# A change to a kernel

A Trainium2 kernel in raw Bass. Each change is traced through the code before it is run; then its result is given, and at the end why.

## The inputs

From the reference program:

~~~python
kernel_name = 'mk_xattn_ffn_d1_seqx_r2_3bbf11'
~~~

The reference program's inputs, by name, type and shape:

~~~text
x: float32 [8, 512, 512]
ctx_1024: float32 [8, 512, 512]
mask_BxS2_bf1: bool [8, 512]
L0_xattn_Wq: float32 [512, 512]
L0_xattn_bq: float32 [512]
L0_xattn_Wk: float32 [512, 512]
L0_xattn_bk: float32 [512]
L0_xattn_Wv: float32 [512, 512]
L0_xattn_bv: float32 [512]
L0_xattn_Wo: float32 [512, 512]
L0_xattn_bo: float32 [512]
L0_ffn_Ws: float32 [512, 8]
L0_ffn_bs: float32 [8]
L0_ffn_W1: float32 [8, 512, 2048]
L0_ffn_b1: float32 [8, 2048]
L0_ffn_W2: float32 [8, 2048, 512]
L0_ffn_b2: float32 [8, 512]
~~~

## The kernel

This version passes the check below. Parts that the changes do not touch are left out, as marked.

~~~python
from contextlib import ExitStack
import concourse.bass as bass
from concourse import mybir
F32 = mybir.dt.float32
F32R = mybir.dt.float32r
BF16 = mybir.dt.bfloat16
F16 = mybir.dt.float16
I32 = mybir.dt.int32
U8 = mybir.dt.uint8
ALU = mybir.AluOpType
ACT = mybir.ActivationFunctionType
AX = mybir.AxisListType
P = 128
QUAD = 32
BANK = 512
MASKED = 2.0 ** 100
class Sem:
    def __init__(self, ctx, nc, name):
        self.sem = ctx.enter_context(nc.semaphore(name))
        self.count = 0
class Queues:
    def __init__(self):
        self.steps = {"pe": [], "act": [], "dve": [], "pool": [], "sp": []}
    def put(self, engine, waits, run, done=None, by=1):
        if done is not None:
            done.count += by
        self.steps[engine].append((list(waits), run, done, by))
        return None if done is None else (done, done.count)
    def emit(self, engine, handle):
        reached = {}
        for waits, run, done, by in self.steps[engine]:
            for sem, value in waits:
                if reached.get(id(sem), 0) < value:
                    handle.wait_ge(sem.sem, value)
                    reached[id(sem)] = value
            last = run(handle)
            if done is not None:
                last.then_inc(done.sem, by)
def attention_moe_kernel(nc, x, ctx_in, mask, Wq, bq, Wk, bk, Wv, bv, Wo, bo,
                         Ws, bs, W1, b1, W2, b2, out, hn_rows, mask_rows):
    B, S, D = x.shape
    SK = ctx_in.shape[1]
    E = Ws.shape[1]
    F = W1.shape[2]
    DH = QUAD
    H = D // DH
    N = B * S
    K = N // E
    DC = D // P
    TB = S // P
    KT = SK // P
    NT = N // P
    HG = P // DH
    GB = H // HG
    NG = B * GB
    SCALE = float(DH) ** -0.5
    EPS = 1e-5
    ROW = hn_rows.shape[1]
# ... lines 59 to 63 left out
    put = q.put
    with ExitStack() as top:
        def sem(name):
            return Sem(top, nc, name)
        def sb(scope, name, shape, dt=F32):
            return scope.enter_context(nc.sbuf_tensor(name, shape, dt))
        NGEN = 6
        ps_att = top.enter_context(nc.psum_tensor("ps_att", [P, BANK], F32))
        ps_den = top.enter_context(nc.psum_tensor("ps_den", [P, BANK], F32))
        ps_gen = [top.enter_context(nc.psum_tensor(f"ps_gen{i}", [P, BANK], F32)) for i in range(NGEN)]
        ident = sb(top, "ident", [P, P])
        probs = sb(top, "probs", [P, NT, E])
        s_const = sem("s_const")
        s_bias_in = sem("s_bias_in")
        put("pool", [], lambda e: e.memset(ident[:, :], 0.0), s_const)
        t_zero = (s_const, s_const.count)
        t_ident = put("pool", [t_zero], lambda e: e.affine_select(
            out=ident[:, :], in_=ident[:, :], compare_op=ALU.not_equal, fill=1.0, base=0,
            pattern=[[-1, P]], channel_multiplier=1), s_const)
        gen_free = [[] for _ in range(NGEN)]
        gen_order = list(range(NGEN))
        deferred = []
        def flush():
            while deferred:
                deferred.pop(0)()
        gen_open = set()
        gen_late = set()
        def take_bank():
            i = next(k for k in gen_order if k not in gen_open)
            gen_order.remove(i)
            gen_order.append(i)
            if i in gen_late:
                flush()
            waits, gen_free[i] = gen_free[i], []
            return i, waits
        s_gen = sem("s_gen")
        s_ev_act = sem("s_ev_act")
        s_ev_dve = sem("s_ev_dve")
        def raw(ap):
            return ap.bitcast(F32)
        def three(psum, pairs, e):
            n = len(pairs)
            for i, ((wh, wl), (mh, ml)) in enumerate(pairs):
                e.matmul(psum, lhsT=wh, rhs=mh, start=(i == 0), stop=False)
                e.matmul(psum, lhsT=wh, rhs=ml, start=False, stop=False)
                last = e.matmul(psum, lhsT=wl, rhs=mh, start=False, stop=(i == n - 1))
            return last
        NX = 4
        s_hn_store = [sem(f"s_hn_store{i}") for i in range(NX)]
        s_probs_store = sem("s_probs_store")
        s_x1_store = [sem(f"s_x1_store{i}") for i in range(NX)]
        t_x1_all, t_hn_all = [], []
        with ExitStack() as p1:
            w_hi = {w: sb(p1, f"w{w}_hi", [P, DC, D], F32R) for w in "qkvo"}
            w_lo = {w: sb(p1, f"w{w}_lo", [P, DC, D], F32R) for w in "qkvo"}
            ws_sb = sb(p1, "ws_sb", [P, DC, QUAD])
            bs_b = sb(p1, "bs_b", [P, E])
            bo_b = sb(p1, "bo_b", [P, D])
            ones = sb(p1, "ones", [P, QUAD])
            bias_cols = sb(p1, "bias_cols", [P, 3 * DC])
            half = sb(p1, "half", [P, 1])
            keep_scale = sb(p1, "keep_scale", [P, B])
            xT = [sb(p1, f"xT_{k}", [P, DC, S], F32R) for k in ("hi", "lo")]
            cT = [sb(p1, f"cT_{k}", [P, DC, SK], F32R) for k in ("hi", "lo")]
            qk = {(w, k): sb(p1, f"{w}T_{k}", [P, S], F32R) for w in "qk" for k in ("hi", "lo")}
            NST = 3
            kst = [sb(p1, f"kst{i}", [P, HG, SK], F32R) for i in range(NST)]
            qst = [sb(p1, f"qst{i}", [P, HG, S], F32R) for i in range(NST)]
            ROW_MASK, ROWS_MAX, ROWS_ALL = 3 * DH, 3 * DH + 1, 3 * DH + 3
            v_sb = sb(p1, "v_sb", [P, KT, D])
            NP_ = 6
            p_ring = [sb(p1, f"p_ring{i}", [P, S]) for i in range(NP_)]
            x_in = [sb(p1, f"x_in{i}", [P, D]) for i in range(NX)]
            maxes = sb(p1, "maxes", [P, HG * TB])
            nmax = [sb(p1, f"nmax_{k}", [HG * TB, P], F32R) for k in ("hi", "lo")]
            rden = sb(p1, "rden", [P, S])
            att_n = sb(p1, "att_n", [P, S])
            oT = [sb(p1, f"oT_{k}", [P, GB, S], F32R) for k in ("hi", "lo")]
            hnT = sb(p1, "hnT", [P, DC, P])
            stat = [sb(p1, f"stat{i}", [P, 6]) for i in range(2)]
            mv = [sb(p1, f"mv{i}", [P, 2]) for i in range(2)]
            rstd = [sb(p1, f"rstd{i}", [P, 1]) for i in range(2)]
            rt_max = sb(p1, "rt_max", [P, TB])
            rt_sum = sb(p1, "rt_sum", [P, TB])
            ones_b = hnT[0:B, 0, :]
            mask_u8 = hnT[0:B, 1, :].bitcast(U8)
            bias_rows = hnT[0:3 * DC, 2, :]
            mask_neg = rden[0:B, :]
            x_in_free = [[] for _ in range(NX)]
            s_x_in = [sem(f"s_x_in{i}") for i in range(NX)]
            x_turn = [0]
            t_xT_read, t_cT_read = [], []
            s_ln = sem("s_ln")
            s_rs = sem("s_rs")
            s_norm = sem("s_norm")
            ln_turn = [0]
            ln_free = [[], []]
            def layernorm(src, dst, t_src, dst_free, then):
                i = ln_turn[0] % 2
                ln_turn[0] += 1
                t = put("dve", t_src + ln_free[i], lambda e: e.bn_stats(stat[i][:, :], src), s_ln)
                t_mv = put("dve", [t], lambda e: e.bn_aggr(mv[i][:, :], stat[i][:, :]), s_ln)
                t = put("dve", [t_mv], lambda e: e.tensor_scalar(rstd[i][:, :], mv[i][:, 1:2], EPS, None, ALU.add), s_ln)
                t = put("pool", [t, t_ws0], lambda e: e.tensor_tensor(rstd[i][:, :], rstd[i][:, :], half[:, :], ALU.pow), s_rs)
                def normalise():
                    tn = put("dve", [t] + dst_free(), lambda e: e.tensor_scalar(
                        dst, src, mv[i][:, 0:1], rstd[i][:, 0:1], ALU.subtract, ALU.mult), s_norm)
                    ln_free[i] = [tn]
                    then(tn)
                return normalise
            def store_split(bank, dst, view, bias, t_full, waits, stored, lo_waits=()):
                if bias is None:
                    t_hi = put("act", [t_full] + waits, lambda e: e.activation(dst[0], view, ACT.Copy), s_ev_act)
                else:
                    t_hi = put("act", [t_full, t_bias] + waits, lambda e: e.activation(
                        dst[0], view, ACT.Identity, bias=bias), s_ev_act)
                def lo():
                    w = [t_full, t_hi, *lo_waits] + waits
                    if bias is None:
                        t_lo = put("dve", w, lambda e: e.tensor_tensor(dst[1], view, raw(dst[0]), ALU.subtract), s_ev_dve)
                    else:
                        t_lo = put("dve", w, lambda e: e.scalar_tensor_tensor(
                            dst[1], view, bias, raw(dst[0]), ALU.add, ALU.subtract), s_ev_dve)
                    gen_free[bank] = [t_hi, t_lo]
                    gen_late.discard(bank)
                    stored(t_hi, t_lo)
                gen_late.add(bank)
                deferred.append(lo)
            t_tr = {}
            loaded = {}
            s_first_in = [sem(f"s_first_in{i}") for i in range(NX)]
            def load_tile(kind, b, t):
                engine, sems = ("sp", s_first_in) if b == 0 else ("pool", s_x_in)
                slot = x_turn[0] % NX
                x_turn[0] += 1
                src = (x_tok if kind == "x" else ctx_tok)[(b * TB + t) * P:(b * TB + t + 1) * P, :]
                tk = put(engine, x_in_free[slot], lambda e: e.dma_start(x_in[slot][:, :], src), sems[slot], 16)
                loaded[kind, b, t] = (slot, tk)
            def normalise_tile(b, t):
                slot, tk = loaded["x", b, t]
                deferred.append(layernorm(x_in[slot][:, :], x_in[slot][:, :], [tk], lambda: [],
                                          lambda tn: loaded.update({("x", b, t): (slot, tn)})))
            def transpose_tile(kind, b, t):
                slot, tk = loaded[kind, b, t]
                dst = xT if kind == "x" else cT
                bank, free = take_bank()
                def run(e):
                    for c in range(DC):
                        last = e.transpose(ps_gen[bank][:, c * P:(c + 1) * P], x_in[slot][:, c * P:(c + 1) * P], ident[:, :])
                    return last
                tf = put("pe", free + [tk, t_ident], run, s_gen)
                x_in_free[slot] = [tf]
                view = ps_gen[bank][:, :].rearrange("p (c t) -> p c t", c=DC)
                cols = [d[:, :, t * P:(t + 1) * P] for d in dst]
                old = t_xT_read if kind == "x" else t_cT_read
                store_split(bank, cols, view, None, tf, list(old),
                            lambda t_hi, t_lo: t_tr.setdefault((kind, b), []).extend([t_hi, t_lo]))
            put("pool", [], lambda e: e.memset(ones[:, :], 1.0), s_const)
            put("pool", [], lambda e: e.memset(half[:, :], -0.5), s_const)
            for i in range(NST):
                put("pool", [(s_const, s_const.count)], lambda e, i=i: e.memset(raw(kst[i][ROW_MASK:P, :, :]), 1.0), s_const)
                put("pool", [(s_const, s_const.count)], lambda e, i=i: e.memset(raw(qst[i][ROW_MASK:P, :, :]), 1.0), s_const)
            t_const = (s_const, s_const.count)
            s_w_in = [sem(f"s_w_in{i}") for i in range(NP_)]
            s_w_hi, s_w_lo = sem("s_w_hi"), sem("s_w_lo")
            stage_free = [[] for _ in range(NP_)]
            t_w, staged = {}, [0]
            def split_weight(w, c, stage, t_in):
                t_hi = put("act", [t_in], lambda e: e.activation(w_hi[w][:, c, :], stage[:, :], ACT.Copy), s_w_hi)
                t_lo = put("dve", [t_in, t_hi], lambda e: e.tensor_tensor(
                    w_lo[w][:, c, :], stage[:, :], raw(w_hi[w][:, c, :]), ALU.subtract), s_w_lo)
                t_w[w] = [t_hi, t_lo]
                return [t_hi, t_lo]
            def load_weight(w, src):
                def chunk(c):
                    slot = staged[0] % NP_
                    staged[0] += 1
                    t_in = put("sp", stage_free[slot], lambda e: e.dma_start(
                        p_ring[slot][:, :], src[c * P:(c + 1) * P, :]), s_w_in[slot], 16)
                    def split():
                        stage_free[slot] = split_weight(w, c, p_ring[slot], t_in)
                    return split
                return [chunk(c) for c in range(DC)]
            def load_wo(c):
                slot = x_turn[0] % NX
                x_turn[0] += 1
                t_in = put("pool", x_in_free[slot], lambda e: e.dma_start(
                    x_in[slot][:, :], Wo[c * P:(c + 1) * P, :]), s_x_in[slot], 16)
                wo_steps.append(lambda: x_in_free.__setitem__(slot, split_weight("o", c, x_in[slot], t_in)))
            wo_steps = []
            for t in range(TB):
                load_tile("c", 0, t)
            wk_steps = load_weight("k", Wk)
            for t in range(TB):
                transpose_tile("c", 0, t)
                flush()
                wk_steps[t]()
            put("sp", [], lambda e: e.dma_start(ws_sb[:, :, 0:E], Ws.rearrange("(c p) n -> p c n", p=P)), s_bias_in, 16)
            put("sp", [], lambda e: e.dma_start(bs_b[:, :], bs.rearrange("(a n) -> a n", a=1).to_broadcast([P, E])), s_bias_in, 16)
            put("sp", [], lambda e: e.dma_start(bo_b[:, :], bo.rearrange("(a n) -> a n", a=1).to_broadcast([P, D])), s_bias_in, 16)
            for n, v in enumerate((bq, bk, bv)):
                put("sp", [], lambda e, n=n, v=v: e.dma_start(
                    bias_rows[n * DC:(n + 1) * DC, :], v.rearrange("(c p) -> c p", p=P)), s_bias_in, 16)
            put("sp", [], lambda e: e.dma_start(mask_u8, mask), s_bias_in, 16)
            t_bias_in = (s_bias_in, s_bias_in.count)
            for t in range(TB):
                load_tile("x", 0, t)
            t_ws0 = put("pool", [t_const], lambda e: e.memset(ws_sb[:, :, E:QUAD], 0.0), s_const)
            s_mask = sem("s_mask")
            t = put("dve", [t_bias_in], lambda e: e.tensor_scalar(
                mask_neg, mask_u8, 1.0, MASKED, ALU.subtract, ALU.mult), s_mask)
            s_mask_store = sem("s_mask_store")
            t_mask = put("sp", [t], lambda e: e.dma_start(raw(mask_rows), mask_neg), s_mask_store, 16)
            mask_any = sb(p1, "mask_any", [B, 1])
            mask_diag = sb(p1, "mask_diag", [B, B])
            s_any = sem("s_any")
            t_ones_b = put("dve", [], lambda e: e.memset(ones_b, SCALE), s_any)
            t_any = put("dve", [t_bias_in], lambda e: e.reduce_max(mask_any[:, :], mask_u8, AX.X), s_any)
            t_any = put("dve", [t_any, t_ident], lambda e: e.tensor_scalar(
                mask_diag[:, :], ident[0:B, 0:B], mask_any[:, 0:1], None, ALU.mult), s_any)
            bank, free = take_bank()
            t = put("pe", free + [t_any, t_ones_b], lambda e, bank=bank: e.matmul(
                ps_gen[bank][:, 0:B], lhsT=ones_b, rhs=mask_diag[:, :], start=True, stop=True), s_gen)
            t_keep = put("dve", [t], lambda e, bank=bank: e.tensor_copy(keep_scale[:, :], ps_gen[bank][:, 0:B]), s_ev_dve)
            gen_free[bank] = [t_keep]
            bank, free = take_bank()
            t = put("pe", free + [t_bias_in, t_ident], lambda e, bank=bank: e.transpose(
                ps_gen[bank][:, 0:3 * DC], bias_rows, ident[0:3 * DC, 0:3 * DC]), s_gen)
            t_bias = put("dve", [t], lambda e, bank=bank: e.tensor_copy(bias_cols[:, :], ps_gen[bank][:, 0:3 * DC]), s_ev_dve)
            gen_free[bank] = [t_bias]
            wq_steps = load_weight("q", Wq)
            for t in range(TB):
                normalise_tile(0, t)
                flush()
                transpose_tile("x", 0, t)
                wq_steps[t]()
            flush()
            v_free = []
            t_v = {}
            def project_v(b, t):
                bank, free = take_bank()
                cols = slice(t * P, (t + 1) * P)
                tf = put("pe", free + t_tr["c", b] + t_w["v"], lambda e: three(
                    ps_gen[bank][:, :], [((cT[0][:, c, cols], cT[1][:, c, cols]),
                                          (w_hi["v"][:, c, :], w_lo["v"][:, c, :])) for c in range(DC)], e), s_gen)
                t_cT_read[:] = [tf]
                tv = put("act", [tf] + v_free, lambda e: e.activation(v_sb[:, t, :], ps_gen[bank][:, :], ACT.Copy), s_ev_act)
                gen_free[bank] = [tv]
                t_v[b] = tv
            s_stack = [{w: sem(f"s_stack_{w}{i}") for w in "qk"} for i in range(NST)]
            s_mask_row = [sem(f"s_mask_row{i}") for i in range(NST)]
            mask_of, t_mask_row = [None] * NST, [None] * NST
            stack_free = [[] for _ in range(NST)]
            t_stack = {}
            qk_free = {(w, k): [] for w in "qk" for k in ("hi", "lo")}
            s_stack_lo = [{w: sem(f"s_stack_lo_{w}{i}") for w in "qk"} for i in range(NST)]
            def project_qk(w, g):
                b, c4 = divmod(g, GB)
                k = g % NST
                src = xT if w == "q" else cT
                dst = qst[k] if w == "q" else kst[k]
                cols = slice(c4 * P, (c4 + 1) * P)
                held = {}
                def begin():
                    held["bank"], free = take_bank()
                    gen_open.add(held["bank"])
                    return free
                def finish(tf):
                    bank = held["bank"]
                    gen_open.discard(bank)
                    gen_order.remove(bank)
                    gen_order.append(bank)
                    (t_xT_read if w == "q" else t_cT_read)[:] = [tf]
                    n = ("q", "k").index(w) * DC + c4
                    store_split(bank, [qk[w, "hi"][:, :], qk[w, "lo"][:, :]], ps_gen[bank][:, :],
                                bias_cols[:, n:n + 1], tf, qk_free[w, "hi"], stack, qk_free[w, "lo"])
                def stack(*parts):
                    order = ("hi", "lo", "hi") if w == "q" else ("hi", "hi", "lo")
                    sems = {"hi": s_stack[k][w], "lo": s_stack_lo[k][w]}
                    for part in ("hi", "lo"):
                        for h in range(HG):
                            for r in range(3):
                                if order[r] != part:
                                    continue
                                put("pool" if w == "k" else "sp", [parts[("hi", "lo").index(part)], t_const] + stack_free[k],
                                    lambda e, h=h, r=r, part=part: e.dma_start(
                                        raw(dst[r * DH:(r + 1) * DH, h, :]), raw(qk[w, part][h * DH:(h + 1) * DH, :])), sems[part], 16)
                    t_hi_out, t_lo_out = [(sm, sm.count) for sm in sems.values()]
                    qk_free[w, "hi"], qk_free[w, "lo"] = [t_hi_out, parts[1]], [t_lo_out]
                    if w == "k" and mask_of[k] != b:
                        mask_of[k] = b
                        src_m = raw(mask_rows[b:b + 1, :]).rearrange("p (a n) -> p a n", a=1).to_broadcast([1, HG, SK])
                        t_mask_row[k] = put("sp", [t_mask, t_const] + stack_free[k], lambda e: e.dma_start(
                            raw(kst[k][ROW_MASK:ROW_MASK + 1, :, :]), src_m), s_mask_row[k], 16)
                    if w == "k":
                        t_stack["mask", g] = t_mask_row[k]
                    t_stack[w, g] = [t_hi_out, t_lo_out]
                def part(i):
                    free = begin() if i == 0 else []
                    wh, wl = w_hi[w][:, i, cols], w_lo[w][:, i, cols]
                    mh, ml = src[0][:, i, :], src[1][:, i, :]
                    psum = ps_gen[held["bank"]][:, :]
                    def run(e):
                        e.matmul(psum, lhsT=wh, rhs=mh, start=(i == 0), stop=False)
                        e.matmul(psum, lhsT=wh, rhs=ml, start=False, stop=False)
                        return e.matmul(psum, lhsT=wl, rhs=mh, start=False, stop=(i == DC - 1))
                    tiles = t_tr["x" if w == "q" else "c", b]
                    assert len(tiles) == 2 * TB
                    waits = free + tiles + t_w[w] if i == 0 else []
                    tf = put("pe", waits, run, s_gen)
                    if i == DC - 1:
                        finish(tf)
                return [lambda i=i: part(i) for i in range(DC)]
            s_max = sem("s_max")
            s_maxrow = [sem(f"s_maxrow{i}") for i in range(NST)]
            t_maxrow = {}
            maxes_free, nmax_free = [], []
            last_max = [None]
            def row_max(g, h, t):
                bank, free = take_bank()
                ks, qs = kst[g % NST], qst[g % NST]
                tf = put("pe", free + t_stack["q", g] + t_stack["k", g] + [t_stack["mask", g]], lambda e: e.matmul(
                    ps_gen[bank][:, :], lhsT=qs[0:ROWS_MAX, h, t * P:(t + 1) * P], rhs=ks[0:ROWS_MAX, h, :],
                    start=True, stop=True), s_gen)
                col = h * TB + t
                tm = put("dve", [tf] + maxes_free, lambda e: e.reduce_max(maxes[:, col:col + 1], ps_gen[bank][:, :], AX.X), s_max)
                gen_free[bank] = [tm]
                last_max[0] = (tf, tm)
            def max_rows(g):
                tf, tm = last_max[0]
                bank, free = take_bank()
                tt = put("pe", free + [tm, t_ident], lambda e: e.transpose(
                    ps_gen[bank][0:HG * TB, 0:P], maxes[:, :], ident[:, :]), s_gen)
                maxes_free[:] = [tt]
                view = ps_gen[bank][0:HG * TB, 0:P]
                t_hi = put("act", [tt] + nmax_free, lambda e: e.activation(nmax[0][:, :], view, ACT.Copy, scale=-1.0), s_ev_act)
                def lo():
                    t_lo = put("dve", [tt, t_hi] + nmax_free, lambda e: e.scalar_tensor_tensor(
                        nmax[1][:, :], view, -1.0, raw(nmax[0][:, :]), ALU.mult, ALU.subtract), s_ev_dve)
                    gen_free[bank] = [t_hi, t_lo]
                    gen_late.discard(bank)
                    sm = s_maxrow[g % NST]
                    for r in range(2):
                        row = ROWS_MAX + r
                        dst = qst[g % NST][row:row + 1, :, :].rearrange("p h (t n) -> p (h t) n", n=P)
                        put("pool", [t_hi, t_lo, tf], lambda e, r=r, dst=dst: e.dma_start(raw(dst), raw(nmax[r][:, :])), sm, 16)
                    nmax_free[:] = [(sm, sm.count)]
                    t_maxrow[g] = (sm, sm.count)
                gen_late.add(bank)
                deferred.append(lo)
            s_st, s_exp, s_av = sem("s_st"), sem("s_exp"), sem("s_av")
            p_free = [[] for _ in range(NP_)]
            p_slot = {}
            sc_turn = [0]
            def scores(g, kt, h):
                ks, qs = kst[g % NST], qst[g % NST]
                slot = sc_turn[0] % NP_
                bank, free = take_bank()
# ... lines 422 to 425 left out
                if kt == KT - 1:
                    stack_free[g % NST] = [ts]
                b = g // GB
                te = put("act", [ts, t_keep] + p_free[slot], lambda e: e.activation(
# ... lines 430 to 437 left out
            soon = []
            nrm_free = [t_mask, t_bias, t_keep]
            def attend(g, kt, psum):
                b, c4 = divmod(g, GB)
                slots = [p_slot[g, kt, h] for h in range(HG)]
                def run(e):
                    for h in range(HG):
                        w = v_sb[:, kt, (c4 * HG + h) * DH:(c4 * HG + h + 1) * DH] if psum is ps_att else ones[:, :]
                        last = e.matmul(psum[h * DH:(h + 1) * DH, :], lhsT=w, rhs=p_ring[slots[h][0]][:, :],
                                        start=(kt == 0), stop=(kt == KT - 1))
                    return last
                ta = put("pe", [s[1] for s in slots] + [t_v[b], t_const] + (list(att_free) if kt == 0 else []), run, s_av)
                for s in slots:
                    p_free[s[0]] = [ta]
# ... lines 452 to 461 left out
                def quarter(n):
                    c = slice(n * P, (n + 1) * P)
                    t = put("dve", [tc], lambda e: e.reciprocal(rden[:, c], rden[:, c]), s_rd)
                    tr[:] = [t]
                def divide():
                    tr[:] = [put("dve", [ta] + tr, lambda e: e.tensor_tensor(att_n[:, :], att_n[:, :], rden[:, :], ALU.mult), s_rd)]
                def split_output():
                    tn = tr[0]
                    bias = bias_cols[:, 2 * DC + c4:2 * DC + c4 + 1]
                    free = list(oT_free)
                    th = put("act", [tn, t_bias] + free, lambda e: e.activation(
                        oT[0][:, c4, :], att_n[:, :], ACT.Identity, bias=bias), s_oh)
                    def lo():
                        tl = put("dve", [tn, th] + free, lambda e: e.scalar_tensor_tensor(
                            oT[1][:, c4, :], att_n[:, :], bias, raw(oT[0][:, c4, :]), ALU.add, ALU.subtract), s_ol)
                        nrm_free[:] = [th, tl]
                        t_oT[b, c4] = [th, tl]
                    deferred.append(lo)
# ... lines 480 to 483 left out
            def normalise_x1(b, t):
                x1_normal.pop(b * TB + t)()
            def load_residual(b, t):
                rows = slice((b * TB + t) * P, (b * TB + t + 1) * P)
                xs = x_turn[0] % NX
                x_turn[0] += 1
                tr = put("pool", x_in_free[xs], lambda e: e.dma_start(x_in[xs][:, :], x_tok[rows, :]), s_x_in[xs], 16)
                residual[b, t] = (xs, tr)
            def add_bias(b, t):
                xs, tr = residual[b, t]
                tr = put("pool", [tr, t_bias_in], lambda e: e.tensor_tensor(x_in[xs][:, :], x_in[xs][:, :], bo_b[:, :], ALU.add), s_x1)
                residual[b, t] = (xs, tr)
# ... lines 496 to 502 left out
                def run(e):
                    for c in chunks:
                        oh, ol = oT[0][:, c, cols], oT[1][:, c, cols]
                        wh, wl = w_hi["o"][:, c, :], w_lo["o"][:, c, :]
                        e.matmul(ps_gen[bank][:, :], lhsT=oh, rhs=wh, start=(c == 0), stop=False)
                        e.matmul(ps_gen[bank][:, :], lhsT=oh, rhs=wl, start=False, stop=False)
                        last = e.matmul(ps_gen[bank][:, :], lhsT=ol, rhs=wh, start=False, stop=(c == GB - 1))
                    return last
                return put("pe", free + t_oT[b, chunks[-1]] + t_w["o"], run, s_gen)
            def output_tile(b, t, chunks=tuple(range(GB))):
# ... lines 513 to 522 left out
                gen_free[bank] = [t1]
                ts = put("sp", [t1], lambda e: e.dma_start(out_tok[rows, :], x1[:, :]), s_x1_store[xs], 16)
                def store_row(th):
                    tsh = put("sp", [th], lambda e: e.dma_start(hn_rows[rows, 0:D], x1[:, :]), s_hn_store[xs], 16)
                    t_hn[n] = (xs, th, tsh)
                x1_normal[n] = layernorm(x1[:, :], x1[:, :], [t1], lambda: [ts], store_row)
# ... lines 529 to 531 left out
            def hnT_of(n):
                return hnT if n < NT - TB else v_sb[:, n - (NT - TB), :].rearrange("p (c t) -> p c t", c=DC)
            def route_tile(b, t):
                n = b * TB + t
                slot, th, tsh = t_hn[n]
                bank, free = take_bank()
                def run(e):
                    for c in range(DC):
                        last = e.transpose(ps_gen[bank][:, c * P:(c + 1) * P], x_in[slot][:, c * P:(c + 1) * P], ident[:, :])
                    return last
                tf = put("pe", free + [th], run, s_gen)
                x_in_free[slot] = [tf, tsh]
                own = hnT_of(n)
                tc = put("act", [tf] + (hnT_free if own is hnT else v_free), lambda e: e.activation(
                    own[:, :, :], ps_gen[bank][:, :].rearrange("p (c t) -> p c t", c=DC), ACT.Copy), s_ev_act)
                gen_free[bank] = [tc]
                held_hnT[n] = tc
            def logits_tile(b, t):
# ... lines 550 to 552 left out
                def run(e):
                    for c in range(DC):
                        last = e.matmul(ps_gen[bank][c * QUAD:(c + 1) * QUAD, 0:P], lhsT=ws_sb[:, c, :], rhs=own[:, c, :],
                                        start=True, stop=True)
                    return last
                tf = put("pe", free + [held_hnT[n], t_bias_in, t_ws0], run, s_gen)
                lgT = own[:, 0, :]
                held_lg[n] = put("act", [tf], lambda e: e.activation(
                    lgT, ps_gen[bank][:, 0:P], ACT.Copy), s_ev_act)
                gen_free[bank] = [held_lg[n]]
            def logits_back(b, t):
                n = b * TB + t
                bank, free = take_bank()
                tf = put("pe", free + [held_lg[n]], lambda e: e.transpose(ps_gen[bank][:, 0:P], hnT_of(n)[:, 0, :], ident[:, :]), s_gen)
                hnT_free[:] = [tf]
                parts = ps_gen[bank][:, 0:P].rearrange("p (c w) -> p w c", w=QUAD)[:, 0:E, :]
                ts = put("dve", [tf], lambda e: e.reduce_sum(probs[:, n, :], parts, AX.X), s_ev_dve)
                gen_free[bank] = [ts]
                tl = put("dve", [ts], lambda e: e.tensor_tensor(probs[:, n, :], probs[:, n, :], bs_b[:, :], ALU.add), s_lg)
                if t == TB - 1:
                    softmax_rows(b, tl)
            def softmax_rows(b, t):
                v = probs[:, b * TB:(b + 1) * TB, :]
                def wide(a):
                    return a[:, :].rearrange("p (t a) -> p t a", a=1).to_broadcast([P, TB, E])
# ... lines 578 to 582 left out
                t = put("dve", [t], lambda e: e.tensor_tensor(v, v, wide(rt_sum), ALU.mult), s_lg)
                rows = hn_rows[b * S:(b + 1) * S, D:D + E].rearrange("(t p) e -> p t e", p=P)
                put("sp", [t], lambda e: e.dma_start(rows, v), s_probs_store, 16)
                return t
            GAPS = 5 * KT
            places = []
            def place(a, b, steps):
                for k, step in enumerate(steps):
                    places.append((a + (b - a) * (k + 0.5) / len(steps), step))
            def each(f, *args):
                return [lambda t=t: f(*args, t) for t in range(TB)]
            for i in range(2, NG):
                k_at, q_at = {2: ((0.0, 0.13), (0.3, 0.45)), 0: ((0.0, 0.14), (0.26, 0.42))}.get(i % GB, ((0.03, 0.22), (0.23, 0.42)))
                place(i - 2 + k_at[0], i - 2 + k_at[1], project_qk("k", i))
                place(i - 2 + q_at[0], i - 2 + q_at[1], project_qk("q", i))
            for i in range(1, NG):
                place(i - 1 + (0.0 if i % GB == 0 else -0.1), i - 1 + 0.66, [lambda h=h, t=t, i=i: row_max(i, h, t) for h in range(HG) for t in range(TB)])
                place(i - 1 + 0.71, i - 1 + 0.74, [lambda i=i: max_rows(i)])
            for b in range(B):
                i = b * GB
                place(i + 0.13, i + 0.28, each(project_v, b))
                if b > 0:
                    place(i - 3 - 0.1, i - 3 + 0.22, each(load_tile, "c", b))
                    place(i - 3 + 0.5, i - 3 + 0.9, each(transpose_tile, "c", b))
                    place(i - 3 + 0.6, i - 3 + 0.95, each(load_tile, "x", b))
                    place(i - 3 + 0.75, i - 2 + 0.12, each(normalise_tile, b))
                    place(i - 2, i - 2 + 0.24, each(transpose_tile, "x", b))
            for b in range(B - 1):
                at = (b + 1) * GB + 0.5
                for step, shift in ((load_residual, -0.24), (add_bias, -0.12), (output_tile, 0.0), (normalise_x1, 0.14), (route_tile, 0.2),
                                    (logits_tile, 0.25), (logits_back, 0.3)):
                    place(at + shift, at + shift + 0.52, each(step, b))
            place(0.0, 0.3, [lambda c=c: load_wo(c) for c in range(DC)])
            place(0.4, 0.85, [lambda c=c: wo_steps[c]() for c in range(DC)])
            places.sort(key=lambda p: p[0])
            for step in project_qk("k", 0) + project_qk("q", 0) + project_qk("k", 1) + project_qk("q", 1) :
                step()
                flush()
            wv_steps = load_weight("v", Wv)
            for h in range(HG):
                for t in range(TB):
                    row_max(0, h, t)
                wv_steps[h]()
            max_rows(0)
            flush()
            def fill(time):
                flush()
                if soon:
                    soon.pop(0)()
                while places and places[0][0] < time:
                    places.pop(0)[1]()
            for i in range(NG):
                for kt in range(KT):
                    before = (i, kt - 1) if kt else (i - 1, KT - 1)
                    time = [i + (5 * kt + n) / GAPS for n in range(1, 6)]
                    scores(i, kt, 0)
# ... lines 639 to 649 left out
                    fill(time[4])
                flush()
            flush()
            for t in range(TB):
                load_residual(B - 1, t)
# ... lines 655 to 660 left out
            while soon:
                soon.pop(0)()
            flush()
            for t in range(TB):
                output_tile(B - 1, t, (GB - 1,))
# ... lines 666 to 669 left out
            for f in (logits_tile, logits_back):
                for t in range(TB):
                    f(B - 1, t)
            t_probs = (s_lg, s_lg.count)
            t_x1_all = [(s, s.count) for s in s_x1_store]
            t_hn_all = [(s, s.count) for s in (*s_hn_store, s_probs_store)]
            t_part1 = [(s, s.count) for s in (s_gen, s_st, s_av, s_ev_act, s_ev_dve, s_exp, s_oh, s_ol, s_nrm, s_rd,
                                              s_norm, s_hnT, s_lg, s_x1)] + t_x1_all + t_hn_all
        FB = 2 * P
        NPIECE = F // FB
        NF = F // P
        TT = K // P
        with ExitStack() as p3:
            NR, NS = 3, 3
            idx = sb(p3, "idx", [P, E, TT], I32)
            w1_raw = [sb(p3, f"w1_raw{i}", [P, DC, FB]) for i in range(NR)]
            w2_raw = [sb(p3, f"w2_raw{i}", [P, 2, D]) for i in range(NR)]
            w1s = [[sb(p3, f"w1_{k}{i}", [P, DC, FB], F32R) for k in ("hi", "lo")] for i in range(NS)]
            w2s = [[sb(p3, f"w2_{k}{i}", [P, 2, D], F32R) for k in ("hi", "lo")] for i in range(NS)]
            rows = [sb(p3, f"rows{i}", [P, ROW]) for i in range(2 * TT)]
            b1_raw = sb(p3, "b1_raw", [P, P])
            b1_cols = sb(p3, "b1_cols", [P, P])
# ... lines 692 to 698 left out
            def load_piece(n):
                ex, j = pieces[n]
                r = n % NR
                w1v = W1[ex, :, j * FB:(j + 1) * FB].rearrange("(c p) f -> p c f", p=P)
                w2v = W2[ex, j * FB:(j + 1) * FB, :].rearrange("(c p) d -> p c d", p=P)
                ta = put("sp", raw_free[r], lambda e: e.dma_start(w1_raw[r][:, :, :], w1v), s_w1_in[r], 16)
                tb = put("sp", raw_free[r], lambda e: e.dma_start(w2_raw[r][:, :, :], w2v), s_w2_in[r], 16)
                t_in[n] = (ta, tb)
            def split_early(n):
                got = []
                for k, (rw, sp_) in enumerate(((w1_raw[n], w1s[n]), (w2_raw[n], w2s[n]))):
                    th = put("act", [t_in[n][k]] + t_part1, lambda e, rw=rw, sp_=sp_: e.activation(
                        sp_[0][:, :, :], rw[:, :, :], ACT.Copy), s_split_act)
                    tl = put("pool", [th], lambda e, rw=rw, sp_=sp_: e.tensor_tensor(
                        sp_[1][:, :, :], rw[:, :, :], raw(sp_[0][:, :, :]), ALU.subtract), s_split_pool)
                    got.append(tl)
                raw_free[n] = [tl]
                t_sp[n] = got
            def split_piece(n):
                r, s = n % NR, n % NS
                got = []
                for k, (rw, sp_) in enumerate(((w1_raw[r], w1s[s]), (w2_raw[r], w2s[s]))):
                    th = put("dve", [t_in[n][k]] + split_free[s][k], lambda e, rw=rw, sp_=sp_: e.tensor_copy(
                        sp_[0][:, :, :], rw[:, :, :]), s_split)
                    tl = put("dve", [th], lambda e, rw=rw, sp_=sp_: e.tensor_tensor(
                        sp_[1][:, :, :], rw[:, :, :], raw(sp_[0][:, :, :]), ALU.subtract), s_split)
                    got.append(tl)
                raw_free[r] = [tl]
                t_sp[n] = got
# ... lines 728 to 730 left out
            HALF = E // 2
            A_N, B_N = QUAD, K // QUAD
            TOK0 = N // 2
            STEP_BITS = 2
            SHIFTS = range(30 - STEP_BITS, -1, -STEP_BITS)
            NCAND = 1 << STEP_BITS
# ... lines 737 to 740 left out
            same = sb(p2, "same", [P, P])
# ... lines 742 to 765 left out
            def dve(waits, run):
                return put("dve", waits, run, s_sel)
            def pool(waits, run):
                return put("pool", waits, run, s_c2)
            t = pool(t_part1, lambda e: e.iota(tok[:, :].rearrange("p (t e) -> p t e", e=E), pattern=[[P, NT], [0, E]], base=-TOK0,
                                               channel_multiplier=1, allow_small_or_imprecise_dtypes=True))
# ... lines 772 to 788 left out
            def run(e):
                for r in range(2):
                    last = e.transpose(ps_gen[bank][:, r * P:(r + 1) * P],
                                       probs[:, r * 16:(r + 1) * 16, :].rearrange("p t e -> p (t e)"), ident[:, :])
                return last
# ... lines 794 to 811 left out
            def run(e):
                for n in range(NT):
                    last = e.matmul(ps_den[:, 0:E], lhsT=ones_h[:, :], rhs=marks[:, n, 0, :], start=(n == 0), stop=(n == NT - 1))
                return last
            t_above = put("pe", [t_marks, t_c2], run, s_tot2)
            def run(e):
                e.matmul(ps_att[:, :], lhsT=tri[:, :], rhs=marks[:, :, :, :].rearrange("p t m e -> p (t m e)"), start=True, stop=False)
                for n in range(NT - 1):
                    last = e.matmul(ps_att[:, (n + 1) * 2 * E:], lhsT=ones_h[:, :],
                                    rhs=marks[:, n:n + 1, :, :].rearrange("p t m e -> p t (m e)").to_broadcast([P, NT - 1 - n, 2 * E]),
                                    start=False, stop=(n == NT - 2))
                return last
# ... lines 824 to 843 left out
                def run(e, hf=hf, psum=psum):
                    for n in range(NT):
                        c = slice(n * E + hf * HALF, n * E + (hf + 1) * HALF)
                        last = e.matmul(psum[:, 0:HALF * B_N], lhsT=hot_a[:, c, :].rearrange("p e a -> p (e a)"),
                                        rhs=hot_b[:, :, c].rearrange("p b e -> p e b"), start=(n == 0), stop=(n == NT - 1))
                    return last
# ... lines 850 to 858 left out
            hT = [[sb(p3, f"hT_{k}{i}", [P, DC, K], F32R) for k in ("hi", "lo")] for i in range(2)]
            gel = [sb(p3, f"gel{i}", [P, K]) for i in range(2)]
            gel_s = [[sb(p3, f"gel_{k}{i}", [P, K], F32R) for k in ("hi", "lo")] for i in range(2)]
# ... lines 862 to 879 left out
            def gather(ex):
                for tt in range(TT):
                    slot = (ex % 2) * TT + tt
                    t_rows[ex, tt] = put("pool", rows_free[slot] + [t_idx[ex]] + t_hn_all, lambda e, slot=slot, tt=tt: e.indirect_dma_start(
                        rows[slot][:, :], None, hn_rows[:, :], bass.IndirectOffsetOnAxis(ap=idx[:, ex, tt:tt + 1], axis=0)), s_rows[slot], 16)
# ... lines 885 to 890 left out
                def run(e):
                    for c in range(DC):
                        last = e.transpose(psum[:, c * P:(c + 1) * P], rows[slot][:, c * P:(c + 1) * P], ident[:, :])
                    return last
# ... lines 895 to 928 left out
                def run(e, tiles=range(TT)):
                    for tt in tiles:
                        c = slice(tt * P, (tt + 1) * P)
                        gh, gl = gel_s[k][0][:, c], gel_s[k][1][:, c]
                        wh, wl = w[0][:, j % 2, :], w[1][:, j % 2, :]
                        e.matmul(ps_y[tt], lhsT=gh, rhs=wh, start=(j == 0), stop=False)
                        e.matmul(ps_y[tt], lhsT=gh, rhs=wl, start=False, stop=False)
                        last = e.matmul(ps_y[tt], lhsT=gl, rhs=wh, start=False, stop=(j == NF - 1))
                    return last
# ... lines 938 to 949 left out
            def load_b2(ex):
                k = ex % 2
                t_b2[ex] = put("sp", b2_free[k] + t_part2 + t_part1, lambda e: e.dma_start(
                    b2_b[k][:, :], b2[ex:ex + 1, :].to_broadcast([P, D])), s_b2[k], 16)
# ... lines 954 to 1002 left out
            def _(e):
                q.emit("sp", e)
            @block.gpsimd
            def _(e):
                q.emit("pool", e)
            @block.scalar
            def _(e):
                q.emit("act", e)
            @block.vector
            def _(e):
                q.emit("dve", e)
            @block.tensor
            def _(e):
                q.emit("pe", e)
_INS = ['x', 'ctx_1024', 'mask_BxS2_bf1', 'L0_xattn_Wq', 'L0_xattn_bq', 'L0_xattn_Wk', 'L0_xattn_bk', 'L0_xattn_Wv',
        'L0_xattn_bv', 'L0_xattn_Wo', 'L0_xattn_bo', 'L0_ffn_Ws', 'L0_ffn_bs', 'L0_ffn_W1', 'L0_ffn_b1', 'L0_ffn_W2',
        'L0_ffn_b2']
def kernel(**inputs):
# ... lines 1021 to 1025 left out
    for name in _INS:
        a = np.ascontiguousarray(inputs[name])
        arrays[f"in_{name}"] = a
        args.append(nc.dram_tensor(f"in_{name}", a.shape, mybir.dt.from_np(a.dtype), kind="ExternalInput").ap())
    b, s, d = inputs['x'].shape
    e = inputs['L0_ffn_Ws'].shape[1]
    out = nc.dram_tensor("out_x", (b, s, d), F32, kind="ExternalOutput").ap()
    hn_rows = nc.dram_tensor("hn_rows", (b * s, d + e), F32, kind="Internal").ap()
    mask_rows = nc.dram_tensor("mask_rows", inputs['mask_BxS2_bf1'].shape, F32R, kind="Internal").ap()
# ... lines 1035 to 1038 left out
~~~

## The check

Each version is built for the chip and then run in the instruction-level simulator with its race detector on. The run must end, and the outputs must be finite and agree with the reference within bounds. A version can fail by a data race, a semaphore race, a deadlock, NaN or inf, wrong values, a read of memory that it has not written, or a refusal by the build. The simulator fills memory that was never written with NaN and refuses most reads of bytes that still belong to an earlier tile.

## Change 1, to the kernel above

~~~diff
--- before.py
+++ after.py
@@ -164,7 +164,7 @@
                 t = put("dve", t_src + ln_free[i], lambda e: e.bn_stats(stat[i][:, :], src), s_ln)
                 t_mv = put("dve", [t], lambda e: e.bn_aggr(mv[i][:, :], stat[i][:, :]), s_ln)
                 t = put("dve", [t_mv], lambda e: e.tensor_scalar(rstd[i][:, :], mv[i][:, 1:2], EPS, None, ALU.add), s_ln)
-                t = put("pool", [t, t_ws0], lambda e: e.tensor_tensor(rstd[i][:, :], rstd[i][:, :], half[:, :], ALU.pow), s_rs)
+                t = put("pool", [t, t_const], lambda e: e.tensor_tensor(rstd[i][:, :], rstd[i][:, :], half[:, :], ALU.pow), s_rs)
                 def normalise():
                     tn = put("dve", [t] + dst_free(), lambda e: e.tensor_scalar(
                         dst, src, mv[i][:, 0:1], rstd[i][:, 0:1], ALU.subtract, ALU.mult), s_norm)
@@ -191,13 +191,18 @@
                 deferred.append(lo)
             t_tr = {}
             loaded = {}
-            s_first_in = [sem(f"s_first_in{i}") for i in range(NX)]
+            s_first_in = {kind: [sem(f"s_first_{kind}{i}") for i in range(TB)] for kind in "xc"}
+            def tile_in(kind, b, slot):
+                return v_sb[:, slot, :] if (kind, b) == ("c", 0) else x_in[slot][:, :]
             def load_tile(kind, b, t):
-                engine, sems = ("sp", s_first_in) if b == 0 else ("pool", s_x_in)
-                slot = x_turn[0] % NX
-                x_turn[0] += 1
                 src = (x_tok if kind == "x" else ctx_tok)[(b * TB + t) * P:(b * TB + t + 1) * P, :]
-                tk = put(engine, x_in_free[slot], lambda e: e.dma_start(x_in[slot][:, :], src), sems[slot], 16)
+                if b == 0:
+                    slot = t
+                    tk = put("sp", [], lambda e: e.dma_start(tile_in(kind, b, slot), src), s_first_in[kind][t], 16)
+                else:
+                    slot = x_turn[0] % NX
+                    x_turn[0] += 1
+                    tk = put("pool", x_in_free[slot], lambda e: e.dma_start(x_in[slot][:, :], src), s_x_in[slot], 16)
                 loaded[kind, b, t] = (slot, tk)
             def normalise_tile(b, t):
                 slot, tk = loaded["x", b, t]
@@ -207,12 +212,14 @@
                 slot, tk = loaded[kind, b, t]
                 dst = xT if kind == "x" else cT
                 bank, free = take_bank()
+                tile = tile_in(kind, b, slot)
                 def run(e):
                     for c in range(DC):
-                        last = e.transpose(ps_gen[bank][:, c * P:(c + 1) * P], x_in[slot][:, c * P:(c + 1) * P], ident[:, :])
+                        last = e.transpose(ps_gen[bank][:, c * P:(c + 1) * P], tile[:, c * P:(c + 1) * P], ident[:, :])
                     return last
                 tf = put("pe", free + [tk, t_ident], run, s_gen)
-                x_in_free[slot] = [tf]
+                if (kind, b) != ("c", 0):
+                    x_in_free[slot] = [tf]
                 view = ps_gen[bank][:, :].rearrange("p (c t) -> p c t", c=DC)
                 cols = [d[:, :, t * P:(t + 1) * P] for d in dst]
                 old = t_xT_read if kind == "x" else t_cT_read
@@ -220,9 +227,6 @@
                             lambda t_hi, t_lo: t_tr.setdefault((kind, b), []).extend([t_hi, t_lo]))
             put("pool", [], lambda e: e.memset(ones[:, :], 1.0), s_const)
             put("pool", [], lambda e: e.memset(half[:, :], -0.5), s_const)
-            for i in range(NST):
-                put("pool", [(s_const, s_const.count)], lambda e, i=i: e.memset(raw(kst[i][ROW_MASK:P, :, :]), 1.0), s_const)
-                put("pool", [(s_const, s_const.count)], lambda e, i=i: e.memset(raw(qst[i][ROW_MASK:P, :, :]), 1.0), s_const)
             t_const = (s_const, s_const.count)
             s_w_in = [sem(f"s_w_in{i}") for i in range(NP_)]
             s_w_hi, s_w_lo = sem("s_w_hi"), sem("s_w_lo")
@@ -251,13 +255,20 @@
                     x_in[slot][:, :], Wo[c * P:(c + 1) * P, :]), s_x_in[slot], 16)
                 wo_steps.append(lambda: x_in_free.__setitem__(slot, split_weight("o", c, x_in[slot], t_in)))
             wo_steps = []
+            for kind in "xc":
+                for t in range(TB):
+                    load_tile(kind, 0, t)
             for t in range(TB):
-                load_tile("c", 0, t)
-            wk_steps = load_weight("k", Wk)
-            for t in range(TB):
+                normalise_tile(0, t)
                 transpose_tile("c", 0, t)
                 flush()
-                wk_steps[t]()
+                transpose_tile("x", 0, t)
+            flush()
+            t_ones_rows = {}
+            def ones_rows(i):
+                for rows in (kst[i], qst[i]):
+                    t_ones_rows[i] = put("pool", [t_const], lambda e, rows=rows: e.memset(raw(rows[ROW_MASK:P, :, :]), 1.0), s_const)
+            ones_rows(0)
             put("sp", [], lambda e: e.dma_start(ws_sb[:, :, 0:E], Ws.rearrange("(c p) n -> p c n", p=P)), s_bias_in, 16)
             put("sp", [], lambda e: e.dma_start(bs_b[:, :], bs.rearrange("(a n) -> a n", a=1).to_broadcast([P, E])), s_bias_in, 16)
             put("sp", [], lambda e: e.dma_start(bo_b[:, :], bo.rearrange("(a n) -> a n", a=1).to_broadcast([P, D])), s_bias_in, 16)
@@ -266,8 +277,7 @@
                     bias_rows[n * DC:(n + 1) * DC, :], v.rearrange("(c p) -> c p", p=P)), s_bias_in, 16)
             put("sp", [], lambda e: e.dma_start(mask_u8, mask), s_bias_in, 16)
             t_bias_in = (s_bias_in, s_bias_in.count)
-            for t in range(TB):
-                load_tile("x", 0, t)
+            wk_steps, wq_steps = load_weight("k", Wk), load_weight("q", Wq)
             t_ws0 = put("pool", [t_const], lambda e: e.memset(ws_sb[:, :, E:QUAD], 0.0), s_const)
             s_mask = sem("s_mask")
             t = put("dve", [t_bias_in], lambda e: e.tensor_scalar(
@@ -291,13 +301,8 @@
                 ps_gen[bank][:, 0:3 * DC], bias_rows, ident[0:3 * DC, 0:3 * DC]), s_gen)
             t_bias = put("dve", [t], lambda e, bank=bank: e.tensor_copy(bias_cols[:, :], ps_gen[bank][:, 0:3 * DC]), s_ev_dve)
             gen_free[bank] = [t_bias]
-            wq_steps = load_weight("q", Wq)
-            for t in range(TB):
-                normalise_tile(0, t)
-                flush()
-                transpose_tile("x", 0, t)
-                wq_steps[t]()
-            flush()
+            for step in wk_steps + wq_steps:
+                step()
             v_free = []
             t_v = {}
             def project_v(b, t):
@@ -345,7 +350,7 @@
                             for r in range(3):
                                 if order[r] != part:
                                     continue
-                                put("pool" if w == "k" else "sp", [parts[("hi", "lo").index(part)], t_const] + stack_free[k],
+                                put("pool" if w == "k" else "sp", [parts[("hi", "lo").index(part)], t_ones_rows[k]] + stack_free[k],
                                     lambda e, h=h, r=r, part=part: e.dma_start(
                                         raw(dst[r * DH:(r + 1) * DH, h, :]), raw(qk[w, part][h * DH:(h + 1) * DH, :])), sems[part], 16)
                     t_hi_out, t_lo_out = [(sm, sm.count) for sm in sems.values()]
@@ -353,7 +358,7 @@
                     if w == "k" and mask_of[k] != b:
                         mask_of[k] = b
                         src_m = raw(mask_rows[b:b + 1, :]).rearrange("p (a n) -> p a n", a=1).to_broadcast([1, HG, SK])
-                        t_mask_row[k] = put("sp", [t_mask, t_const] + stack_free[k], lambda e: e.dma_start(
+                        t_mask_row[k] = put("sp", [t_mask, t_ones_rows[k]] + stack_free[k], lambda e: e.dma_start(
                             raw(kst[k][ROW_MASK:ROW_MASK + 1, :, :]), src_m), s_mask_row[k], 16)
                     if w == "k":
                         t_stack["mask", g] = t_mask_row[k]
@@ -615,7 +620,7 @@
             place(0.0, 0.3, [lambda c=c: load_wo(c) for c in range(DC)])
             place(0.4, 0.85, [lambda c=c: wo_steps[c]() for c in range(DC)])
             places.sort(key=lambda p: p[0])
-            for step in project_qk("k", 0) + project_qk("q", 0) + project_qk("k", 1) + project_qk("q", 1) :
+            for step in project_qk("k", 0) + project_qk("q", 0) + [lambda: ones_rows(1), lambda: ones_rows(2)] + project_qk("k", 1) + project_qk("q", 1) :
                 step()
                 flush()
             wv_steps = load_weight("v", Wv)
~~~

### Trace

**Step 1. The hunks in order.**
- `layernorm`: the pool `pow` waits on `t_const` instead of `t_ws0`. It touches `half` and `rstd`.
- `load_tile`: `s_first_in` becomes a dict of two lists of TB semaphores. The ctx tiles of batch 0 go to `v_sb[:, slot, :]`, the x tiles of batch 0 to `x_in[t]`, and `x_turn` does not move for b = 0.
- `transpose_tile`: it reads `tile` from `tile_in`; `x_in_free` is not set for ctx batch 0.
- The memsets of `kst`/`qst` rows 96 to 127 are removed from before `t_const`, which now names a smaller count.
- Start-up loop: all eight loads come first, then normalise, ctx transpose and x transpose per t. `ones_rows(i)` is new, and `ones_rows(0)` is issued here.
- `load_tile("x", 0, t)` is replaced by `wk_steps, wq_steps = load_weight("k", Wk), load_weight("q", Wq)`.
- The later x loop is replaced by `for step in wk_steps + wq_steps: step()`.
- `stack`: the stack DMAs and the mask-row DMA wait on `t_ones_rows[k]`.
- Prologue: `ones_rows(1)` and `ones_rows(2)` are placed between the projections of groups 0 and 1.

**Step 2. Sizes.** The view `"p (c t) -> p c t", c=DC` of a 512-column bank must match a `P`-wide column slice, so DC = 4 and D = 512. `row_max` fills a bank with SK columns, so SK is 512 and KT = 4. The transposes and `v_sb[:, slot, :]` with slots 0 to 3 then fit with TB = 4. The constants `NP_ = 6`, `NX = 4` and `NST = 3` are printed and unchanged.

**Step 3. Does `t_const` cover `half`?** `s_const` counts ident memset 1, affine_select 2, `ones` 3, `half` 4. `t_const` is (s_const, 4). The memset of `half` is put just before, and `layernorm` is first called after `t_const` is assigned. `pow` reads `half` after count 4. Later increments (`ones_rows`, `t_ws0`) all wait on `t_const` themselves, so none can stand in for the first four. The old name `t_ws0` would now have been undefined at the call. This hunk holds.

**Step 4. Do the batch-0 tiles land and stay?** x tile t goes into `x_in[t]` on `s_first_in["x"][t]`, 16 each, one DMA per semaphore. ctx tile t goes into `v_sb[:, t, :]` on its own semaphore. `normalise_tile(0, t)` appends the normalise step; `transpose_tile("c", 0, t)` reads (slot, tk) with tk the DMA token; `flush()` runs the normalise step, which sets `loaded["x", 0, t]` to (slot, tn). `transpose_tile("x", 0, t)` then waits on tn. For t = 0, 2 and 3 the order is the same, and the `flush()` after the loop stores the last low halves. Each dictionary has eight `t_tr` entries per kind, as the assert `len(tiles) == 2 * TB` requires.

Can `project_v` overwrite a ctx tile before its transpose? Its matmul waits on `t_tr["c", b]`, whose evacuations each waited on that tile's transpose, and the act write waits on that matmul's `tf`. The chain closes even with `v_free = []`.

**Step 5. Does `x_turn` agree with the next users?** Formerly eight loads left it at 8, slot 0. Now it is 0, slot 0. `load_wo(0)` waits on `x_in_free[0] = [tf]` from the x transpose, which itself follows tn. No hole.

**Step 6. Semaphores and operands.** Four semaphores are added against the 256 on the core, of which some are reserved. `tile[:, c * P:(c + 1) * P]` slices an access pattern in fp32 SBUF, a legal transpose input like the `x_in` slice.

**Step 7. Do the ones rows arrive before the stack DMAs?** `ones_rows(0)` gives counts 5 and 6; `t_ones_rows[0]` is 6, the qst memset. The stacks of group 0 wait for 6. `ones_rows(1)` and `ones_rows(2)` run as steps before `project_qk("k", 1)` and before any group 2 stack, so no key is missing. The mask row is written after the memset through the same wait. Pool queue order for memsets is FIFO by the Trainium skill, and both memsets write partitions 96 to 127, the same cores each time. Nothing fails here.

**Step 8. Are the weight staging slots free when reused?** `chunk` computes `slot = staged[0] % NP_` and puts the DMA with `stage_free[slot]` as it stands at that moment:
`t_in = put("sp", stage_free[slot], lambda e: e.dma_start(p_ring[slot][:, :], ...), s_w_in[slot], 16)`.
`stage_free[slot]` is only assigned in `split()`, which is the step returned for later.

Trips by hand:
- Wk chunks 0 to 3: staged 0 to 3, slots 0, 1, 2, 3, waits [], each semaphore at 16.
- Wq chunks 0 and 1: staged 4, 5, slots 4, 5, waits [], 16.
- Wq chunk 2: staged 6, slot 6 % 6 = 0. No step has run, so `stage_free[0]` is still []. The DMA has no wait, and `s_w_in[0]` goes to 32.
- Wq chunk 3: staged 7, slot 1, again [], `s_w_in[1]` to 32.

Before the change the wk steps ran in the ctx loop, ahead of `load_weight("q", Wq)`, so slot 0 carried [t_hi, t_lo]. Now nothing does.

**Step 9. Does any other wait on SP order it?** SP issues the eight tile loads (waits []), the bias, Ws and mask loads (waits []), then the eight weight loads (waits []). The mask store with a wait on `s_mask` is put after them. So the two DMAs into `p_ring[0]` are issued with no wait between them. The Trainium skill states that two DMAs on one queue are not ordered in their completion; only the completion semaphore orders them. Wk rows 0 to 127 and Wq rows 256 to 383 are both written to `p_ring[0]` unordered, and Wq's write is also unordered with act's and dve's reads in `split_weight("k", 0, ...)`. The finding is a race on `p_ring[0]` and `p_ring[1]`, on every schedule.

**Step 10. What else follows from it?** Act waits `s_w_in[0] >= 16` for Wk chunk 0, and this count can be met by increments of either DMA, so the wait is ambiguous as well. In act's queue that wait stands behind eight evacuations of transposes, which need the loads, the layer norms and the PE. SP issues the second write without waiting for anything, so the conflicting write is probably met before the ambiguous wait. Should the race be ignored, Wk's first two chunks would likely be Wq data and the values wrong.

**Step 11. Later loads.** `load_weight("v", Wv)` comes after all the steps: staged 8 to 11, slots 2 to 5, with `stage_free` set by Wk chunks 2, 3 and Wq chunks 0, 1. These waits are right.

**Step 12. Weighing.** The certain fault is the reuse of `p_ring[0]` and `p_ring[1]` with an empty wait list. Its first form is two unordered DMA writes to the same SBUF bytes; the shared semaphore is second, wrong values third. The forecast is a data race.

Verdict before the run: it fails with a data race (chance of passing: 3 in 100).

### Result

The version failed with a data race.

~~~text
RaceCondition: Single-core race (core 0)
WRITE(p_ring0) without proper synchronization with prior op WRITE(p_ring0) that updates s_w_in0 to 16, but this WRITE only waited on s_w_in0 >= 0. Both are SDMA packets (numbered per (queue, engine) ring, over the whole run, in the order their producers registered them): prior is packets on HWDGE queue of SP (qSPDynamicHW) engines 0,1,2,3,4,5,6,7,8,9,10,11,12,13,14,15 (#15 on engine 0); current is packets on HWDGE queue of SP (qSPDynamicHW) engines 0,1,2,3,4,5,6,7,8,9,10,11,12,13,14,15 (#21 on engine 0): same ring (engine 0), but no packet from #15 up to (not including) #21 carries DMB or WB,  [cut]
Prior Instruction I-67 :  SP DMACopy out=[dt.float32@p_ring0_set:[[512, 128], [1, 512]]] in=[dt.float32@in_L0_xattn_Wk_set:[[512, 128], [1, 512]]] queue=qSPDynamicHW mode=Copy oob_is_err=True cce_op=AluOpType.bypass single_packet=False ant_dge_precooked=True  update:S[s_w_in0]+=16
Current Instruction I-73 :  SP DMACopy out=[dt.float32@p_ring0_set:[[512, 128], [1, 512]]] in=[dt.float32@in_L0_xattn_Wq_set+131072:[[512, 128], [1, 512]]] queue=qSPDynamicHW mode=Copy oob_is_err=True cce_op=AluOpType.bypass single_packet=False ant_dge_precooked=True  update:S[s_w_in0]+=16
~~~

## Trying a fix

Step 8 found this: `p_ring0` is written by Wk chunk 0 (I-67) and, having waited on `s_w_in0 >= 0`, by Wq chunk 2 (I-73, offset 131072, row 256). Wk's splits must set `stage_free` before Wq's loads are put; otherwise slot 1 races likewise.

~~~diff
--- before.py
+++ after.py
@@ -278,5 +278,5 @@
             put("sp", [], lambda e: e.dma_start(mask_u8, mask), s_bias_in, 16)
             t_bias_in = (s_bias_in, s_bias_in.count)
-            wk_steps, wq_steps = load_weight("k", Wk), load_weight("q", Wq)
+            wk_steps = load_weight("k", Wk)
             t_ws0 = put("pool", [t_const], lambda e: e.memset(ws_sb[:, :, E:QUAD], 0.0), s_const)
             s_mask = sem("s_mask")
@@ -302,5 +302,8 @@
             t_bias = put("dve", [t], lambda e, bank=bank: e.tensor_copy(bias_cols[:, :], ps_gen[bank][:, 0:3 * DC]), s_ev_dve)
             gen_free[bank] = [t_bias]
-            for step in wk_steps + wq_steps:
+            for step in wk_steps:
+                step()
+            wq_steps = load_weight("q", Wq)
+            for step in wq_steps:
                 step()
             v_free = []
~~~

Wq chunks 2 and 3 now wait for both splits of Wk chunks 0 and 1, which also orders their increments after the waits for 16. SP now stops there, but those splits need only loads already issued, so no deadlock arises. The remaining risk is `s_const`: `ones_rows(1)` and `ones_rows(2)` do not wait for `t_ws0`, and rely on Pool's order. That is a small doubt; a pass is likely. Chance of passing: 84 in 100.

The patched version failed with a data race.

~~~text
RaceCondition: Serialization hazard (Pool instruction with Q7 core 6 writing SBUF partitions 96-111 then Pool instruction with Q7 core 0 writing SBUF partitions 96-111): the earlier instruction is Pool instruction #13 and engine Pool is only synchronized with Pool instructions through #12 when the current instruction issues; two Q7 cores both reading, or both writing, the same 16 SBUF partitions at the same time can corrupt data and hang the Pool engine (seen on trn2 hardware). Make the Pool engine wait for the earlier instruction's completion before it issues the current one.
Earlier instruction:
I-988 :  PL TensorTensor wait:S[s_ln]>=12 out=[dt.float32@rstd1_set:[[1, 128], [1, 1]]] in=[dt.float32@rstd1_set:[[1, 128], [1, 1]], dt.float32@half_set:[[1, 128], [1, 1]]] op=AluOpType.pow  update:S[s_rs]++1
Current instruction:
[cut]
~~~

### A second try, on top of the first

The first fault is gone: the weight-slot race no longer shows, and a fault that it hid does. I-988, Pool instruction #13, is the fourth `pow`: it waits for `s_ln` 12, at three increments per tile. Its core 6 writes partitions 96-111 of `rstd1`. The current instruction is cut; by the code it is the first memset of `ones_rows(0)`, whose operand starts at `ROW_MASK` = 96, so core 0 writes those partitions. Its `t_const` is only count 4 and does not cover the `pow`. Change 1 moved these memsets behind the `pow` operations. Pool must wait at each switch of mapping: the same slip stands at `t_ws0` after `ones_rows(0)`, at `ones_rows(1)` after `t_ws0`, and at the next batch's `pow` after `ones_rows(2)`.

~~~diff
--- before.py
+++ after.py
@@ -165,5 +165,5 @@
                 t_mv = put("dve", [t], lambda e: e.bn_aggr(mv[i][:, :], stat[i][:, :]), s_ln)
                 t = put("dve", [t_mv], lambda e: e.tensor_scalar(rstd[i][:, :], mv[i][:, 1:2], EPS, None, ALU.add), s_ln)
-                t = put("pool", [t, t_const], lambda e: e.tensor_tensor(rstd[i][:, :], rstd[i][:, :], half[:, :], ALU.pow), s_rs)
+                t = put("pool", [t, (s_const, s_const.count)], lambda e: e.tensor_tensor(rstd[i][:, :], rstd[i][:, :], half[:, :], ALU.pow), s_rs)
                 def normalise():
                     tn = put("dve", [t] + dst_free(), lambda e: e.tensor_scalar(
@@ -268,5 +268,5 @@
             def ones_rows(i):
                 for rows in (kst[i], qst[i]):
-                    t_ones_rows[i] = put("pool", [t_const], lambda e, rows=rows: e.memset(raw(rows[ROW_MASK:P, :, :]), 1.0), s_const)
+                    t_ones_rows[i] = put("pool", [(s_rs, s_rs.count), (s_const, s_const.count)], lambda e, rows=rows: e.memset(raw(rows[ROW_MASK:P, :, :]), 1.0), s_const)
             ones_rows(0)
             put("sp", [], lambda e: e.dma_start(ws_sb[:, :, 0:E], Ws.rearrange("(c p) n -> p c n", p=P)), s_bias_in, 16)
@@ -279,5 +279,5 @@
             t_bias_in = (s_bias_in, s_bias_in.count)
             wk_steps = load_weight("k", Wk)
-            t_ws0 = put("pool", [t_const], lambda e: e.memset(ws_sb[:, :, E:QUAD], 0.0), s_const)
+            t_ws0 = put("pool", [(s_const, s_const.count)], lambda e: e.memset(ws_sb[:, :, E:QUAD], 0.0), s_const)
             s_mask = sem("s_mask")
             t = put("dve", [t_bias_in], lambda e: e.tensor_scalar(
~~~

`ones_rows(0)` now waits for `s_rs` 4 and `s_const` 4, `t_ws0` for 6, `ones_rows(1)` for 7, and the next `pow` for 11, so Pool never changes core mapping with work in flight. Every added wait names an earlier Pool instruction, so it cannot close a cycle. The chain also orders the `s_const` increments. The doubt left is a Pool compute instruction in left-out lines between `ones_rows(2)` and that `pow`. Chance of passing: 87 in 100.

The patched version passed the check.

The run confirms the two mends together; none of the three Pool waits was tested alone, and the patched version was not run on a chip. It cures both faults. It gives up early issue of Wq: chunks 0 and 1 had free slots, yet now also stand behind the mask store's wait on SP; loading them before it would mend that. "Pool never changes core mapping with work in flight" remains likely, as left-out lines may hold Pool work. The second try was wrong that the slip also stood at the next batch's `pow`. Group 2's K stack DMAs are issued on Pool, wait for `t_ones_rows[2]`, which is `s_const` 11, and are put before that `pow`, so Pool has already waited for `ones_rows(2)`. `emit` therefore adds no wait for 11 at the `pow`, and in batch 0 the new pair is the same count 4 as `t_const`; the line in `layernorm` changes no wait, and the other two lines make the second mend.

## Why change 1 failed

The first deciding rule is in the message, and step 9 states it: one queue does not order the writes of two DMAs; a wait on the completion semaphore does. Before the change the `wk_steps` ran ahead of Wq's load, so a reused slot carried `[t_hi, t_lo]`.

The second rule is in the second message: two Q7 cores must not both read, or both write, the same 16 partitions at the same time. The Trainium skill's GPSIMD page adds that consecutive Pool instructions are no barrier between cores. Cores are counted from the operand's start partition, so queue order is no cure. Before the change each short memset waited for the Pool instruction ahead of it, `t_ws0` waited for them all, and every `pow` waited for `t_ws0`.

A chip could be harmed too: nothing keeps Wq chunk 2 off `p_ring0` until Wk chunk 0 has been split (not run). The second hazard is real on trn2.

The trace in hindsight. The forecast was right for the first failure. Steps 8 and 9 decided it; slot 1 follows from the same arithmetic and is not named in the message. The ambiguous wait of step 10 is gone from the patched version, because Wq chunk 2 now waits for splits that already waited on that 16. Step 10's wrong weights remain not run.

Step 7 is false where it ends "Nothing fails here": it compares the short memsets only with each other, and leaves out the `pow` before them and the `t_ws0` memset after the first pair. The first try's forecast doubted `ones_rows(1)` and `ones_rows(2)`, but the run stopped sooner, by the code at `ones_rows(0)`.

To carry over. When loads into a staging ring are hoisted ahead of the steps that consume them, count the loads issued against the slots, and check that each reused slot's free list is already filled when its wait list is taken. When a Pool instruction that starts at another partition is moved, look before and after it for Pool instructions in which another core reads, or writes, the same 16 partitions as it does. Check that Pool has waited for the earlier of the two, directly or through another engine, by the time it issues the later; that wait may stand at any Pool step between them.
